# A change to a kernel

A Trainium2 kernel in raw Bass. Each change is traced through the code before it is run; then its result is given, and at the end why.

## The inputs

The reference program's inputs, by name, type and shape:

~~~text
x: float32 [16, 128, 256]
ctx_1024: float32 [16, 128, 256]
g_xattn: float32 [1]
g_ffn: float32 [1]
L0_xattn_wq: float32 [256, 256]
L0_xattn_bq: float32 [256]
L0_xattn_wk: float32 [256, 256]
L0_xattn_bk: float32 [256]
L0_xattn_wv: float32 [256, 256]
L0_xattn_bv: float32 [256]
L0_xattn_wo: float32 [256, 256]
L0_xattn_bo: float32 [256]
L0_ffn_ln_gamma: float32 [256]
L0_ffn_ln_beta: float32 [256]
L0_ffn_Wr: float32 [8, 256]
L0_ffn_W12: float32 [8, 2048, 256]
L0_ffn_W3: float32 [8, 256, 1024]
~~~

## The kernel

This version passes the check below. Parts that the changes do not touch are left out, as marked.

~~~python
from contextlib import ExitStack
import concourse.bass as bass
from concourse import mybir
F32 = mybir.dt.float32
F32R = mybir.dt.float32r
BF16 = mybir.dt.bfloat16
F16 = mybir.dt.float16
I32 = mybir.dt.int32
U32 = mybir.dt.uint32
ALU = mybir.AluOpType
ACT = mybir.ActivationFunctionType
AX_X = mybir.AxisListType.X
P = 128
SEQS, T, D = 16, 128, 256
H, HD = 16, 16
DC = D // P
SB = 2
XCUT = (0, 2, 6, 11, 16)
NSB = SEQS // SB
GH = 4
GPS = H // GH
NG = SB * GPS
E, K, FF = 8, 2, 1024
TOKENS = SEQS * T
CAP = -(-(-(-TOKENS * K * 5 // 4)) // E)
CT = CAP // P
ROW = D + E + 1
CHUNKS = ((0, 384), (384, 256))
FT = FF // P
CT0 = CHUNKS[0][1] // P
UNIT = 2048
NU = 3
VW = 3 * HD + 2
NEG = -3.0e38
PSCALE = 16384.0
EPS = 1e-5
CLAMP = 10000.0
CONSTS = 11 + 3 * E - 1
HR = P // HD
KM = 16 * HR // 2
LATE = 1.0e6
def gated_block(nc, x, ctxT, gates, biases, wqT, wkT, wvT, woT, bo, gamma, beta, wrT, w12T, w3T, out):
    with ExitStack() as top:
        def sem(name):
            return top.enter_context(nc.semaphore(name))
        def sb(stack, name, shape, dt):
            return stack.enter_context(nc.sbuf_tensor(name, shape, dt))
        buf = nc.dram_tensor("expert_rows", (E * CAP, ROW), F32).ap()
# ... lines 49 to 54 left out
        pa = ExitStack()
# ... lines 56 to 60 left out
        ve_all = sb(pa, "ve_all", [P, SEQS], F32)
        xn1 = sb(pa, "xn1", [P, SB, D], F32)
        cT = [sb(pa, f"cT{i}", [P, DC, SB * T], F32) for i in range(2)]
        xT = sb(pa, "xT", [P, DC, SB * T], F32)
        qT = sb(pa, "qT", [P, DC, SB * T], F32)
        q2 = [sb(pa, f"q2_{i}", [P, 2, DC, SB * T], F32R) for i in range(2)]
        kT = sb(pa, "kT", [P, DC, SB * T], F32)
        k2 = sb(pa, "k2", [P, 2, DC, SB * T], F32R)
        vf = sb(pa, "vf", [P, SB, D], F32)
        vr = vf
        V3 = [sb(pa, f"V3_{i}", [P, SB, H, VW], BF16) for i in range(2)]
        nm = [sb(pa, f"nm{i}", [P, GH], F32) for i in range(2)]
        p32 = [sb(pa, f"p32_{i}", [P, GH, T], F32) for i in range(2)]
        pT = [sb(pa, f"pT{i}", [P, 2, GH, T], F16) for i in range(2)]
        osum = sb(pa, "osum", [P, 8, HD], F32)
        orec = sb(pa, "orec", [P, 8], F32)
        oN = sb(pa, "oN", [P, D], F32)
        oT = sb(pa, "oT", [P, DC, T], F32)
        xbo = [sb(pa, f"xbo{i}", [P, SB, D], F32) for i in range(2)]
        wq = sb(pa, "wq", [P, DC, D], F32)
        wk = sb(pa, "wk", [P, DC, D], F32)
        wv = sb(pa, "wv", [P, DC, D], F32)
        wo = sb(pa, "wo", [P, DC, D], F32)
        wr = sb(pa, "wr", [P, DC, E], F32)
        bqkv = sb(pa, "bqkv", [P, 3, DC], F32)
        bq4 = sb(pa, "bq4", [P, DC], F32)
        bob = sb(pa, "bob", [P, D], F32)
        tbo = sb(pa, "tbo", [P, D], F32)
        gab = sb(pa, "gab", [P, D], F32)
        beb = sb(pa, "beb", [P, D], F32)
        gate = sb(pa, "gate", [P, 2], F32)
        tg = sb(pa, "tg", [P, 2], F32)
        identb = sb(pa, "identb", [P, P], BF16)
        causal = sb(pa, "causal", [P, GH, T], BF16)
        before = sb(pa, "before", [P, P], BF16)
        onesb = sb(pa, "onesb", [P, P], BF16)
        iota_i = sb(pa, "iota_i", [P, 2, E], I32)
        iota8 = sb(pa, "iota8", [P, E], F32)
        ebase = sb(pa, "ebase", [P, E], F32)
        tokid = sb(pa, "tokid", [P, SEQS], I32)
        padrow = sb(pa, "padrow", [P, CT, ROW], F32)
        zrow = sb(pa, "zrow", [P, D], F32)
        mhalf = sb(pa, "mhalf", [P, SEQS], F32)
        xr = [sb(pa, f"xr{i}", [P, SB, ROW], F32) for i in range(2)]
        xnT = sb(pa, "xnT", [P, DC, SB * T], F32)
        st2 = sb(pa, "st2", [P, SB, 6], F32)
        mv2 = sb(pa, "mv2", [P, SB, 2], F32)
        lnv = sb(pa, "lnv", [P, SB], F32)
        lnr = sb(pa, "lnr", [P, SB], F32)
        lgc = sb(pa, "lgc", [P, SB, E], F32)
        lgs = sb(pa, "lgs", [P, SB, E], F32)
        lex = sb(pa, "lex", [P, SB, E], F32)
        lsm = sb(pa, "lsm", [P, SB], F32)
        lse = sb(pa, "lse", [P, SB], F32)
        lrc = sb(pa, "lrc", [P, SB], F32)
        prob = sb(pa, "prob", [P, SB, E], F32)
        top8 = sb(pa, "top8", [P, SB, 8], F32)
        topi = sb(pa, "topi", [P, SB, 8], U32)
        pick = sb(pa, "pick", [P, K, SB, E], F32)
        member = sb(pa, "member", [P, SB, E], BF16)
        seen = sb(pa, "seen", [P, E], BF16)
        seen_add = sb(pa, "seen_add", [P, E], F32)
        late = sb(pa, "late", [P, SB, E], F32)
        slot0 = sb(pa, "slot0", [P, SB, E], F32)
        slot = sb(pa, "slot", [P, SB, E], F32)
        pslot = sb(pa, "pslot", [P, K, SB, E], F32)
        two_e = sb(pa, "two_e", [P, E], F32)
        many = sb(pa, "many", [P, E], F32)
        many_e = sb(pa, "many_e", [P, E], F32)
        flagf = sb(pa, "flagf", [P, 1], F32)
        lower = sb(pa, "lower", [P, E, E], F32)
        many_l = sb(pa, "many_l", [P, E, E], F32)
        pastf = sb(pa, "pastf", [P, E], F32)
        slotu = [sb(pa, f"slotu{i}", [P, K * SB], U32) for i in range(2)]
        pa.close()
        pc = top
        wh0 = sb(pc, "wh0", [P, NU, UNIT], F32R)
        wl0 = sb(pc, "wl0", [P, NU, UNIT], F32R)
        wh1 = sb(pc, "wh1", [P, NU, UNIT], F32R)
        wl1 = sb(pc, "wl1", [P, NU, UNIT], F32R)
        bXh = [sb(pc, f"bXh{i}", [P, DC, CAP], F32R) for i in range(2)]
        bXl = [sb(pc, f"bXl{i}", [P, DC, CAP], F32R) for i in range(2)]
        hH = [sb(pc, f"hH{c}", [P, FT, w], F32R) for c, (_, w) in enumerate(CHUNKS)]
        hL = [sb(pc, f"hL{c}", [P, FT, w], F32R) for c, (_, w) in enumerate(CHUNKS)]
        sil = [sb(pc, f"sil{i}", [P, 384], F32) for i in range(2)]
        hF = [sb(pc, f"hF{i}", [P, 384], F32) for i in range(2)]
        ysc = [sb(pc, f"ysc{i}", [P, CT, D], F32) for i in range(2)]
        Wh, Wl = [wh0, wh1], [wl0, wl1]
        bank = [top.enter_context(nc.psum_tensor(f"bank{i}", [P, 512], F32)) for i in range(8)]
        S, Tb, O = bank[0:2], bank[2:4], bank[4:6]
        Xo, Xp = bank[6], bank[7]
        K0, Q0 = bank[4:6]
        Gb, Ub, Yb, Xc = bank[0:2], bank[2:4], bank[4:6], bank[6:8]
        ld_x = [sem(f"ld_x{i}") for i in range(len(XCUT) - 1)]
        ld_ctx = [sem(f"ld_ctx{i}") for i in range(2)]
        ld_wq, ld_wk, ld_wv, ld_wo, ld_wr = (sem(n) for n in ("ld_wq", "ld_wk", "ld_wv", "ld_wo", "ld_wr"))
        ld_b, ld_g, ld_c = sem("ld_b"), sem("ld_g"), sem("ld_c")
        ld_pad, st_x2 = sem("ld_pad"), sem("st_x2")
        ld_st = [sem(f"ld_st{i}") for i in range(2)]
        ld_rows = [sem(f"ld_rows{i}") for i in range(2)]
        ld_rows_rest = sem("ld_rows_rest")
        const_mem, pool_chain = sem("const_mem"), sem("pool_chain")
        pad_ok, ident_ok, const_ok, bias_ok = sem("pad_ok"), sem("ident_ok"), sem("const_ok"), sem("bias_ok")
        gates_ok, pool_ln1, pool_xbo = sem("gates_ok"), sem("pool_ln1"), sem("pool_xbo")
        dve_st, dve_mv1, dve_xn1 = sem("dve_st"), sem("dve_mv1"), sem("dve_xn1")
        pool_xc, pool_xn1 = sem("pool_xc"), sem("pool_xn1")
        pe_xT, act_xT, pe_q, act_q, pe_k, act_kT = (sem(n) for n in ("pe_xT", "act_xT", "pe_q", "act_q", "pe_k", "act_kT"))
        act_q32, act_k32, pool_kl, pool_ql = (sem(n) for n in ("act_q32", "act_k32", "pool_kl", "pool_ql"))
        km_zero, ld_km = [sem("km_zero0"), sem("km_zero1")], [sem("ld_km0"), sem("ld_km1")]
        pe_v, pe_bo, dve_bo, act_vf, act_v1, pool_vr, act_v2, pool_v3 = (sem(n) for n in ("pe_v", "pe_bo", "dve_bo", "act_vf", "act_v1", "pool_vr", "act_v2", "pool_v3"))
        pe_s, dve_max, act_exp = (sem(n) for n in ("pe_s", "dve_max", "act_exp"))
        pe_t, act_hi, dve_lo, pe_pv, dve_os, dve_rec, dve_on = (sem(n) for n in ("pe_t", "act_hi", "dve_lo", "pe_pv", "dve_os", "dve_rec", "dve_on"))
        pe_oT, act_oT, pe_y, dve_x2 = (sem(n) for n in ("pe_oT", "act_oT", "pe_y", "dve_x2"))
        dve_st2, dve_mv2, pool_rs2, pool_xg, pool_xr, dve_xg, dve_xr, pool_tok = (sem(n) for n in (
            "dve_st2", "dve_mv2", "pool_rs2", "pool_xg", "pool_xr", "dve_xg", "dve_xr", "pool_tok"))
        pe_x2T, act_x2T, pe_lg, dve_lg, dve_r, dve_c, act_ex = (sem(n) for n in ("pe_x2T", "act_x2T", "pe_lg", "dve_lg", "dve_r", "dve_c", "act_ex"))
        pool_sent = sem("pool_sent")
        dve_lgs, dve_mem, dve_wp, pe_rk, dve_rk, dve_idx = (sem(n) for n in ("dve_lgs", "dve_mem", "dve_wp", "pe_rk", "dve_rk", "dve_idx"))
# ... lines 179 to 188 left out
        R_CHAIN = 4
        C_CHAIN = 3
        R_SLOT = 5
        PIECES = 12
        QW = UNIT // 4
        def more_rows(flags, e):
            return ((flags >> e) & 1) > 0
        def x_tile(i):
            return x_all[:, bass.ds(i * D, D)]
        block = top.enter_context(nc.Block())
        @block.sync
        def _(sp):
            def load_x(s):
                a, b = XCUT[s], XCUT[s + 1]
                sp.dma_start(xv[:, a:b, :], xrows[:, a:b, :]).then_inc(ld_x[s], 16)
            def load_w(dst, src, done):
                sp.dma_start(dst[:, :, :], src.rearrange("(c p) o -> p c o", p=P)).then_inc(done, 16)
            def load_ctx(n, par):
                sp.dma_start(cT[par][:, :, :], ctxT[:, bass.ds(n * SB * T, SB * T)].rearrange("(c p) t -> p c t", p=P))\
                  .then_inc(ld_ctx[par], 16)
            def load_stage(u, src):
                sp.dma_start(stage[u % 2][:, :], src).then_inc(ld_st[u % 2], 16)
# ... lines 211 to 222 left out
            def spread_keys(n, par):
                sp.wait_ge(pool_kl, n + 1)
                for a in range(HR):
                    r = slice(a * HD, (a + 1) * HD)
                    sp.dma_start(kM[par][r, :, a:H:HR, :].bitcast(F32), k2[r, :, :, :].bitcast(F32)).then_inc(ld_km[a // GH], 16)
            def pad(experts):
                for e in experts:
                    sp.dma_start(buf[e * CAP:(e + 1) * CAP, :].rearrange("(j p) w -> p j w", p=P),
                                 padrow[:, :, :]).then_inc(ld_pad, 16)
# ... lines 232 to 238 left out
            def store_x2(n):
                sp.wait_ge(dve_x2, SB * n + SB)
                sp.dma_start(out[0:TOKENS, :].rearrange("(i p) d -> p i d", p=P)[:, bass.ds(n * SB, SB), :],
                             x_all[:, bass.ds(n * SB * D, SB * D)].rearrange("p (i d) -> p i d", d=D)).then_inc(st_x2, 16)
            def turn(n, par):
                sp.wait_ge(pe_v, n - 1)
                load_ctx(n, par)
                if isinstance(n, int) and n == 2:
                    pad(range(E // 2, E))
                    sp.dma_start(out[TOKENS:TOKENS + CAP, :].rearrange("(j p) d -> p j d", p=P),
                                 zrow[:, :].unsqueeze(1).to_broadcast([P, CT, D])).then_inc(ld_pad, 16)
                spread_keys(n, par)
                store_x2(n - 2)
# ... lines 252 to 260 left out
            def w3_piece(e):
                return w3T[e].rearrange("(f p) d -> p f d", p=P)
            def load_rows(e, par):
                sp.dma_start(rows[par][:, :, :], buf[bass.ds(e * CAP, CAP), :].rearrange("(c p) w -> p c w", p=P))\
                  .then_inc(ld_rows[par], 16)
# ... lines 266 to 287 left out
            def fetch(e, par):
                if isinstance(e, int) and e < 2:
                    load_rows(e, par)
                    load_weights(e, par, (0, 1, 2))
                else:
                    load_weights(e, par, (0, 1))
                    sp.wait_ge(expert_added, e - 1)
                    load_rows(e, par)
                    load_weights(e, par, (2,))
# ... lines 297 to 301 left out
        def _(pool):
            chained = [0]
            def then(ins):
                chained[0] += 1
                ins.then_inc(pool_chain, 1)
                pool.wait_ge(pool_chain, chained[0])
# ... lines 308 to 314 left out
            pool.iota(iota_i[:, 0, :], pattern=[[1, E]], base=0, channel_multiplier=0).then_inc(const_mem, 1)
            pool.iota(iota_i[:, 1, :], pattern=[[CAP, E]], base=0, channel_multiplier=0).then_inc(const_mem, 1)
            pool.wait_ge(const_mem, 9)
            pool.affine_select(out=ident32[:, :], in_=ident32[:, :], compare_op=ALU.not_equal, fill=1.0, base=0,
                               pattern=[[-1, P]], channel_multiplier=1).then_inc(ident_ok, 1)
            pool.iota(padrow[:, :, D + E].bitcast(I32), pattern=[[P, CT]], base=TOKENS, channel_multiplier=1).then_inc(pad_ok, 1)
            def keys_low(n):
                pool.wait_ge(act_kT, n + 1)
                pool.tensor_tensor(k2[:, 1, :, :], kT[:, :, :], k2[:, 0, :, :].bitcast(F32), ALU.subtract).then_inc(pool_kl, 1)
            def queries_low(n, par):
                pool.wait_ge(act_q, n + 1)
                pool.tensor_tensor(q2[par][:, 1, :, :], qT[:, :, :], q2[par][:, 0, :, :].bitcast(F32), ALU.subtract).then_inc(pool_ql, 1)
            def rstd1(a, b):
                pool.wait_ge(dve_mv1, b)
                then(pool.tensor_scalar(ve_all[:, a:b], mv_all[:, a:b, 1], EPS, None, ALU.add))
                pool.tensor_tensor(rs_all[:, a:b], ve_all[:, a:b], mhalf[:, a:b], ALU.pow).then_inc(pool_ln1, 1)
# ... lines 331 to 337 left out
            pool.wait_ge(ld_b, 16)
            pool.tensor_scalar(bq4[:, :], bqkv[:, 0, :], HD ** -0.5, None, ALU.mult).then_inc(bias_ok, 1)
            pool.memset(onesb[:, :], 1.0).then_inc(const_ok, 1)
            pool.memset(seen[:, :], 0.0).then_inc(const_ok, 1)
            for v3 in V3:
                pool.memset(v3[:, :, :, 3 * HD:3 * HD + 1], 1.0).then_inc(const_ok, 1)
                pool.memset(v3[:, :, :, 3 * HD + 1:VW], 0.0).then_inc(const_ok, 1)
            for e in range(E):
                pool.memset(two_e[:, e:e + 1], float(2 ** e)).then_inc(const_ok, 1)
            pool.tensor_copy(iota8[:, :], iota_i[:, 0, :]).then_inc(const_ok, 1)
            pool.tensor_copy(ebase[:, :], iota_i[:, 1, :]).then_inc(const_ok, 1)
# ... lines 349 to 356 left out
            def values_rest(n, par):
                pool.wait_ge(act_v1, n + 1)
                pool.tensor_tensor(vr[:, :, :].rearrange(vh, d=HD), vf[:, :, :].rearrange(vh, d=HD), V3[par][:, :, :, 0:HD], ALU.subtract)\
                    .then_inc(pool_vr, 1)
            def values_third(n, par):
                pool.wait_ge(act_v2, n + 1)
                pool.tensor_tensor(V3[par][:, :, :, 2 * HD:3 * HD], vr[:, :, :].rearrange(vh, d=HD), V3[par][:, :, :, HD:2 * HD], ALU.subtract)\
                    .then_inc(pool_v3, 1)
            def residual(n, par, prev1):
                if prev1:
                    pool.wait_ge(dve_x2, SB * n - SB)
                pool.tensor_tensor(xbo[par][:, :, :], x_all[:, bass.ds(n * SB * D, SB * D)].rearrange("p (i d) -> p i d", d=D),
                                   tbo[:, :].unsqueeze(1).to_broadcast([P, SB, D]), ALU.add).then_inc(pool_xbo, 1)
            def normalize_inputs(n):
                pool.wait_ge(pe_xT, n)
                seqs = bass.ds(n * SB, SB)
                pool.tensor_tensor(xn1[:, :, :], x_all[:, bass.ds(n * SB * D, SB * D)].rearrange("p (i d) -> p i d", d=D),
                                   mv_all[:, seqs, 0].unsqueeze(2).to_broadcast([P, SB, D]), ALU.subtract).then_inc(pool_xc, 1)
                pool.wait_ge(pool_xc, n - 1)
                pool.tensor_tensor(xn1[:, :, :], xn1[:, :, :], rs_all[:, seqs].unsqueeze(2).to_broadcast([P, SB, D]), ALU.mult)\
                    .then_inc(pool_xn1, 1)
            def norm2(m, j):
                i = SB * m + j
                pool.wait_ge(dve_mv2, i + 1).then_inc(pool_passed, 1)
                pool.tensor_scalar(lnv[:, j:j + 1], mv2[:, j, 1:2], 1.0 + EPS, EPS * EPS, ALU.mult, ALU.add).then_inc(pool_rs2, 1)
                pool.wait_ge(pool_rs2, 2 * i + 1)
                pool.tensor_tensor(lnr[:, j:j + 1], lnv[:, j:j + 1], mhalf[:, 0:1], ALU.pow).then_inc(pool_rs2, 1)
            def normalize2(m, mpar, j, reuse):
                i = SB * m + j
                if j == 0 and reuse is not None:
                    pool.wait_ge(scattered[mpar], 16 * K * SB * reuse)
                r = xr[mpar][:, j, 0:D]
                pool.tensor_tensor(r, x_tile(i), mv2[:, j, 0:1].to_broadcast([P, D]), ALU.subtract).then_inc(pool_xg, 1)
                pool.wait_ge(pool_rs2, 2 * i + 2)
                pool.wait_ge(pool_xg, 3 * i + 1)
                pool.tensor_tensor(r, r, lnr[:, j:j + 1].to_broadcast([P, D]), ALU.mult).then_inc(pool_xg, 1)
                pool.wait_ge(pool_xg, 3 * i + 2)
                pool.tensor_tensor(r, r, gab[:, :], ALU.mult).then_inc(pool_xg, 1)
                pool.wait_ge(pool_xg, 3 * i + 3)
                pool.tensor_tensor(r, r, beb[:, :], ALU.add).then_inc(pool_xr, 1)
            def token_numbers(m, mpar):
                if isinstance(m, int) and m == NSB - 1:
                    pool.wait_ge(dve_xr, SB).then_inc(pool_passed, 1)
                pool.tensor_copy(xr[mpar][:, :, D + E:ROW].bitcast(I32), tokid[:, bass.ds(m * SB, SB)].unsqueeze(2)).then_inc(pool_tok, 1)
            def dispatch(m, mpar):
                pool.wait_ge(pool_tok, m + 1).then_inc(pool_passed, 1)
                pool.wait_ge(dve_wp, m + 1).then_inc(pool_passed, 1)
                pool.wait_ge(dve_idx, m + 1).then_inc(pool_passed, 1)
                for r in range(K):
                    for j in range(SB):
                        c = r * SB + j
                        pool.indirect_dma_start(out=buf, out_offset=bass.IndirectOffsetOnAxis(slotu[mpar][:, c:c + 1], 0),
                                                in_=xr[mpar][:, j, :], in_offset=None, bounds_check=E * CAP - 1,
                                                oob_is_err=False).then_inc(scattered[mpar], 16)
            def body(n, par, prev1, prev2, cur, nxt, nxt2, reuse):
                if cur:
# ... lines 413 to 461 left out
            def add_tile(e, par, c, done):
                pool.wait_ge(dve_ysc, CT * e + c + 1).then_inc(pool_passed, 1)
                pool.indirect_dma_start(out=out, out_offset=bass.IndirectOffsetOnAxis(rows[par][:, c, D + E:ROW].bitcast(U32), 0),
                                        in_=ysc[par][:, c, :], in_offset=None, bounds_check=TOKENS + CAP - 1,
                                        oob_is_err=True, compute_op=ALU.add).then_inc(done, 16)
            def add_rows(e, par):
                for c in range(CT0):
                    add_tile(e, par, c, added)
                before_e = pool.value_load(past[0:1, bass.ds(e, 1)], min_val=0, max_val=E - 1)
                with pool.If(more_rows(flags, e)):
                    for c in range(CT0, CT):
                        add_tile(e, par, c, added2)
                    pool.wait_ge(added, 16 * CT0 * (e + 1)).then_inc(pool_passed, 1)
                    pool.wait_ge(added2, 16 * (CT - CT0) * (before_e + 1)).then_inc(expert_added, 1)
                with pool.Else():
                    pool.wait_ge(added, 16 * CT0 * (e + 1)).then_inc(expert_added, 1)
# ... lines 478 to 484 left out
        def _(act):
            act.dma_start(gate[:, :], gates.partition_broadcast(P)).then_inc(ld_g, 16)
            act.dma_start(bqkv[:, :, :], biases).then_inc(ld_b, 16)
            def exps_of_logits(m):
                act.wait_ge(dve_lgs, m + 1)
                act.activation(lex[:, :, :], lgs[:, :, :], ACT.Exp).then_inc(act_ex, 1)
            def x2_columns(m, bank):
                act.wait_ge(pe_x2T, m + 1)
                act.activation(xnT[:, :, :], bank[:, :].rearrange("p (c t) -> p c t", c=DC), ACT.Copy).then_inc(act_x2T, 1)
            def input_columns(n):
                act.wait_ge(pe_xT, n + 1)
                act.activation(xT[:, :, :], Xp[:, :].rearrange("p (c t) -> p c t", c=DC), ACT.Copy).then_inc(act_xT, 1)
            def queries(n, par, bank, prev1):
                act.wait_ge(pe_q, n + 1)
                if prev1:
                    act.wait_ge(pool_ql, n)
                for t in range(DC):
                    act.activation(qT[:, t, :], bank[:, t * SB * T:(t + 1) * SB * T], ACT.Identity,
                                   bias=bq4[:, t:t + 1], scale=HD ** -0.5).then_inc(act_q32, 1)
                act.wait_ge(act_q32, DC * (n + 1))
                act.activation(q2[par][:, 0, :, :], qT[:, :, :], ACT.Copy).then_inc(act_q, 1)
            def keys(n, bank, prev1):
                act.wait_ge(pe_k, n + 1)
                if prev1:
                    act.wait_ge(pool_kl, n)
                for t in range(DC):
                    act.activation(kT[:, t, :], bank[:, t * SB * T:(t + 1) * SB * T], ACT.Identity, bias=bqkv[:, 1, t:t + 1])\
                       .then_inc(act_k32, 1)
                if prev1:
                    for half in ld_km:
                        act.wait_ge(half, KM * n)
                act.wait_ge(act_k32, DC * (n + 1))
                act.activation(k2[:, 0, :, :], kT[:, :, :], ACT.Copy).then_inc(act_kT, 1)
            def values(n, bank):
                act.wait_ge(pe_v, n + 1)
                act.activation(vf[:, :, :], bank[:, :].rearrange("p (b d) -> p b d", d=D), ACT.Copy).then_inc(act_vf, 1)
            def values1(n, par):
                act.wait_ge(act_vf, n + 1)
                act.activation(V3[par][:, :, :, 0:HD], vf[:, :, :].rearrange("p b (h d) -> p b h d", d=HD), ACT.Copy).then_inc(act_v1, 1)
            def values2(n, par):
                act.wait_ge(pool_vr, n + 1)
                act.activation(V3[par][:, :, :, HD:2 * HD], vr[:, :, :].rearrange("p b (h d) -> p b h d", d=HD), ACT.Copy).then_inc(act_v2, 1)
            def output_columns(i, bank):
                act.wait_ge(pe_oT, i + 1)
                act.activation(oT[:, :, :], bank[:, 0:D].rearrange("p (c t) -> p c t", c=DC), ACT.Copy).then_inc(act_oT, 1)
            def exps(G, g, early):
                act.wait_ge(dve_max, G + 1)
                if not early:
                    act.wait_ge(pe_t, G - 1)
                for h in range(GH):
                    ins = act.activation(p32[g % 2][:, h, :], S[g % 2][:, h * T:(h + 1) * T], ACT.Exp, bias=nm[g % 2][:, h:h + 1])
                ins.then_inc(act_exp, 1)
            def high_probs(G, g, early):
                act.wait_ge(pe_t, G + 1)
                if not early:
                    act.wait_ge(pe_pv, G - 1)
                act.activation(pT[g % 2][:, 0, :, :], Tb[g % 2][:, :].rearrange("p (h t) -> p h t", h=GH), ACT.Copy, scale=PSCALE).then_inc(act_hi, 1)
            def body(n, par, prev1, prev2, cur, nxt):
                for g in range(NG):
                    G = NG * n + g
# ... lines 545 to 568 left out
            act.wait_ge(ld_g, 16)
            act.activation(tg[:, :], gate[:, :], ACT.Tanh).then_inc(gates_ok, 1)
            act.wait_ge(ld_b, 16)
            keys(0, K0, False)
# ... lines 573 to 577 left out
            act.activation(kM[1][:, 1, :, :].rearrange("p h (a t) -> p (h a) t", t=P),
                           ident32[:, :].unsqueeze(1).to_broadcast([P, 2 * H, P]), ACT.Copy, scale=0.0).then_inc(km_zero[1], 1)
            values2(0, 0)
            body(0, 0, False, False, True, True)
# ... lines 582 to 596 left out
            def stage_uses(i, par, k):
                s = (par + k) % 2
                return 3 * i + sum(1 for pp_, kk in ((0, 0), (0, 1), (0, 2), (1, 0), (1, 1), (1, 2))
                                   if (pp_ + kk) % 2 == s and (pp_, kk) <= (par, k))
            def high(i, par, q12):
                k, q = q12 // 4, q12 % 4
                s = (par + k) % 2
                if q == 0:
                    act.wait_ge(ld_st[s], 16 * stage_uses(i, par, k))
                act.activation(Wh[par][:, k, q * QW:(q + 1) * QW], stage[s][:, q * QW:(q + 1) * QW], ACT.Copy)\
                    .then_inc(act_wh, 1)
            def rows_high(e, par, a):
                c, d = a // 2, a % 2
                o, w = CHUNKS[c]
                act.wait_ge(pe_bT, 4 * e + a + 1)
                act.activation(bXh[par][:, d, o:o + w], Xc[a % 2][:, 0:w], ACT.Copy).then_inc(act_bh, 1)
            def hidden_high(e, j):
                c, f = j // FT, j % FT
                w = CHUNKS[c][1]
                act.wait_ge(dve_h, 16 * e + j + 1)
                act.activation(hH[c][:, f, :], hF[j % 2][:, 0:w], ACT.Copy).then_inc(act_hh, 1)
# ... lines 618 to 672 left out
        def _(dve):
            def stats1(a, b):
                for i in range(a, b):
                    if i in XCUT:
                        dve.wait_ge(ld_x[XCUT.index(i)], 16)
                    dve.bn_stats(st_all[:, i, :], xv[:, i, :]).then_inc(dve_st, 1)
                for i in range(a, b):
                    dve.wait_ge(dve_st, i + 1)
                    dve.bn_aggr(mv_all[:, i, :], st_all[:, i, :]).then_inc(dve_mv1, 1)
            def normalize_inputs(n):
                if not (isinstance(n, int) and n == 0):
                    dve.wait_ge(pe_xT, n)
                for j in range(SB):
                    i = SB * n + j
                    dve.tensor_scalar(xn1[:, j, :], x_tile(i), mv_all[:, bass.ds(i, 1), 0], rs_all[:, bass.ds(i, 1)],
                                      ALU.subtract, ALU.mult).then_inc(dve_xn1, 1)
            def stats2(m, j):
                i = SB * m + j
                dve.wait_ge(dve_x2, i + 1)
                dve.bn_stats(st2[:, j, :], x_tile(i)).then_inc(dve_st2, 1)
                dve.wait_ge(dve_st2, i + 1).then_inc(dve_passed, 1)
                dve.bn_aggr(mv2[:, j, :], st2[:, j, :]).then_inc(dve_mv2, 1)
            def normalize2(j):
                m, mpar = NSB - 1, (NSB - 1) % 2
                i = SB * m + j
                dve.wait_ge(pool_rs2, 2 * i + 2)
                if j == 0:
                    dve.wait_ge(scattered[mpar], 16 * K * SB * (m // 2))
                r = xr[mpar][:, j, 0:D]
                dve.scalar_tensor_tensor(r, x_tile(i), mv2[:, j, 0:1], gab[:, :], ALU.subtract, ALU.mult).then_inc(dve_xg, 1)
                dve.wait_ge(dve_xg, j + 1)
                dve.scalar_tensor_tensor(r, r, lnr[:, j:j + 1], beb[:, :], ALU.mult, ALU.add).then_inc(dve_xr, 1)
            def clip_logits(m, bank):
                dve.wait_ge(pe_lg, m + 1)
                dve.tensor_scalar(lgc[:, :, :], bank[:, 0:SB * E].rearrange("p (j e) -> p j e", e=E), -CLAMP, CLAMP, ALU.max, ALU.min)\
                   .then_inc(dve_lg, 1)
            def sort_logits(m):
                dve.wait_ge(dve_lg, m + 1).then_inc(dve_passed, 1)
                for j in range(SB):
                    ins = dve.max(top8[:, j, :], lgc[:, j, :])
                ins.then_inc(dve_c, 1)
            def shift_logits(m):
                dve.wait_ge(dve_c, C_CHAIN * m + 1)
                dve.tensor_tensor(lgs[:, :, :], lgc[:, :, :], top8[:, :, 0:1].to_broadcast([P, SB, E]), ALU.subtract)\
                   .then_inc(dve_lgs, 1)
            def sum_exps(m):
                dve.wait_ge(act_ex, m + 1)
                dve.tensor_reduce(lsm[:, :], lex[:, :, :], AX_X, ALU.add).then_inc(dve_r, 1)
            def guard_sum(m):
                dve.wait_ge(dve_r, R_CHAIN * m + 1)
                dve.tensor_scalar(lse[:, :], lsm[:, :], 1e-12, None, ALU.add).then_inc(dve_r, 1)
            def invert_sum(m):
                dve.wait_ge(dve_r, R_CHAIN * m + 2)
                dve.reciprocal(lrc[:, :], lse[:, :]).then_inc(dve_r, 1)
            def expert_probs(m):
                dve.wait_ge(dve_r, R_CHAIN * m + 3)
                dve.tensor_tensor(prob[:, :, :], lex[:, :, :], lrc[:, :].unsqueeze(2).to_broadcast([P, SB, E]), ALU.mult).then_inc(dve_r, 1)
            def sort_experts(m):
                dve.wait_ge(dve_c, C_CHAIN * m + 1).then_inc(dve_passed, 1)
                for j in range(SB):
                    ins = dve.max_index(topi[:, j, :], top8[:, j, :], lgc[:, j, :])
                ins.then_inc(dve_c, 1)
            def pick_experts(m):
                dve.wait_ge(dve_c, C_CHAIN * m + 2)
                dve.tensor_tensor(pick[:, :, :, :], iota8[:, :].unsqueeze(1).unsqueeze(1).to_broadcast([P, K, SB, E]),
                                  topi[:, :, 0:K].rearrange("p j r -> p r j").unsqueeze(3).to_broadcast([P, K, SB, E]), ALU.is_equal).then_inc(dve_c, 1)
            def members(m):
                dve.wait_ge(dve_c, C_CHAIN * m + 3)
                dve.tensor_tensor(member[:, :, :], pick[:, 0, :, :], pick[:, 1, :, :], ALU.add).then_inc(dve_mem, 1)
            def gate_columns(m, mpar):
                dve.wait_ge(dve_r, R_CHAIN * m + 4)
                dve.tensor_scalar(xr[mpar][:, :, D:D + E], prob[:, :, :], tg[:, 1:2], None, ALU.mult).then_inc(dve_wp, 1)
            def shifted_logits(m, bank):
                clip_logits(m, bank)
                sort_logits(m)
                shift_logits(m)
            def all_probs(m, mpar):
                sum_exps(m)
                guard_sum(m)
                invert_sum(m)
                expert_probs(m)
                gate_columns(m, mpar)
            def choose_experts(m):
                sort_experts(m)
                pick_experts(m)
                members(m)
            def slots(m, mpar, bank, probs_between=False):
                dve.wait_ge(pe_rk, m + 1)
                rk = bank[:, 0:SB * E].rearrange("p (j e) -> p j e", e=E)
                dve.tensor_scalar(late[:, :, :], rk, float(CAP), LATE, ALU.is_ge, ALU.mult).then_inc(dve_rk, 1)
                dve.tensor_tensor(slot0[:, :, :], rk, ebase[:, :].unsqueeze(1).to_broadcast([P, SB, E]), ALU.add).then_inc(dve_rk, 1)
                dve.tensor_reduce(seen_add[:, :], member[:, :, :].rearrange("p j e -> p e j"), AX_X, ALU.add).then_inc(dve_rk, 1)
                if probs_between:
                    invert_sum(m)
                dve.wait_ge(dve_rk, R_SLOT * m + 3)
                dve.tensor_tensor(slot[:, :, :], slot0[:, :, :], late[:, :, :], ALU.add).then_inc(dve_rk, 1)
                dve.tensor_tensor(seen[:, :], seen[:, :], seen_add[:, :], ALU.add)
                if probs_between:
                    expert_probs(m)
                dve.wait_ge(dve_rk, R_SLOT * m + 4)
                dve.tensor_tensor(pslot[:, :, :, :], pick[:, :, :, :], slot[:, :, :].unsqueeze(1).to_broadcast([P, K, SB, E]), ALU.mult)\
                   .then_inc(dve_rk, 1)
                if probs_between:
                    gate_columns(m, mpar)
                dve.wait_ge(dve_rk, R_SLOT * m + 5)
                with nc.allow_low_precision(reason="whole numbers, one of the eight summands is not zero"):
                    dve.tensor_reduce(slotu[mpar][:, :].rearrange("p (r j) -> p r j", j=SB), pslot[:, :, :, :], AX_X, ALU.add).then_inc(dve_idx, 1)
            def largest(G, g):
                dve.wait_ge(pe_s, G + 1)
                dve.tensor_reduce(nm[g % 2][:, :], S[g % 2][:, :].rearrange("p (h t) -> p h t", t=T), AX_X, ALU.max, negate=True)\
                   .then_inc(dve_max, 1)
            def low_probs(G, g):
                dve.wait_ge(act_hi, G + 1)
                dve.scalar_tensor_tensor(pT[g % 2][:, 1, :, :], Tb[g % 2][:, :].rearrange("p (h t) -> p h t", h=GH), PSCALE,
                                         pT[g % 2][:, 0, :, :], ALU.mult, ALU.subtract).then_inc(dve_lo, 1)
            def heads_out(kk, k, early):
                ob = O[k % 2][:, 0:8 * VW].rearrange("p (h w) -> p h w", w=VW)
                dve.wait_ge(pe_pv, 2 * kk + 2)
                if not early:
                    dve.wait_ge(dve_on, kk)
                dve.tensor_reduce(osum[:, :, :], ob[:, :, 0:3 * HD].rearrange("p h (c d) -> p h d c", d=HD), AX_X, ALU.add)\
                   .then_inc(dve_os, 1)
                dve.reciprocal(orec[:, :], ob[:, :, 3 * HD]).then_inc(dve_rec, 1)
                dve.wait_ge(dve_os, kk + 1)
                dve.wait_ge(dve_rec, kk + 1)
                return ob
            def heads_scale(kk, k, seq_before):
                if k % 2 == 0 and seq_before is not None:
                    dve.wait_ge(pe_oT, seq_before + 1)
                dve.tensor_tensor(oN[:, (k % 2) * P:(k % 2 + 1) * P].rearrange("p (h d) -> p h d", d=HD), osum[:, :, :],
                                  orec[:, :].unsqueeze(2).to_broadcast([P, 8, HD]), ALU.mult).then_inc(dve_on, 1)
            def gated(n, par, b, bank):
                i = SB * n + b
                dve.wait_ge(pe_y, i + 1)
                dve.wait_ge(pool_xbo, n + 1)
                dve.scalar_tensor_tensor(x_tile(i), bank[:, 0:D], tg[:, 0:1], xbo[par][:, b, :], ALU.mult, ALU.add).then_inc(dve_x2, 1)
            def body(half, par, prev1, prev2, prev3, cur, nxt):
                n = 2 * half + par
                HPS = 2 * SB
                for g in range(NG):
                    G = NG * n + g
                    routed = n - 2 if prev2 else None
                    if g in (2, 6) and prev1:
                        gated(n - 1, 1 - par, g // 4, Xo)
                    if g == 4 and prev2:
                        clip_logits(routed, Xo)
# ... lines 819 to 855 left out
            def zero_keys(par, part, half):
                dve.tensor_scalar(kM[par][:, part, half * H // 2:(half + 1) * H // 2, :].rearrange("p h (a t) -> p (h a) t", t=P),
                                  ident32[:, :].unsqueeze(1).to_broadcast([P, H, P]), 0.0, None, ALU.mult).then_inc(km_zero[par], 1)
            dve.wait_ge(ident_ok, 1)
            zero_keys(0, 0, 0)
# ... lines 861 to 872 left out
            dve.wait_ge(pe_bo, 1)
            dve.tensor_tensor(bob[:, :], bob[:, :], Tb[0][:, 0:D], ALU.add).then_inc(dve_bo, 1)
            dve.wait_ge(const_ok, CONSTS)
            dve.wait_ge(gates_ok, 1)
# ... lines 877 to 907 left out
            dve.wait_ge(pe_cnt, 1)
            dve.tensor_scalar(many[:, :], Xo[:, 0:E], float(CHUNKS[0][1]), None, ALU.is_gt).then_inc(dve_cnt, 1)
            dve.wait_ge(dve_cnt, 1)
            dve.tensor_tensor(many_e[:, :], many[:, :], two_e[:, :], ALU.mult).then_inc(dve_cnt, 1)
            dve.wait_ge(dve_cnt, 2)
            dve.tensor_reduce(flagf[:, :], many_e[:, :], AX_X, ALU.add).then_inc(dve_cnt, 1)
            dve.wait_ge(dve_cnt, 3)
            dve.tensor_copy(flag[:, :], flagf[:, :]).then_inc(flag_ok, 1)
            dve.tensor_tensor(many_l[:, :, :], many[:, :].unsqueeze(1).to_broadcast([P, E, E]), lower[:, :, :], ALU.mult).then_inc(dve_cnt, 1)
            dve.wait_ge(dve_cnt, 4)
            dve.tensor_reduce(pastf[:, :], many_l[:, :, :], AX_X, ALU.add).then_inc(dve_cnt, 1)
            dve.wait_ge(dve_cnt, 5)
            dve.tensor_copy(past[:, :], pastf[:, :]).then_inc(flag_ok, 1)
            def stage_uses(i, par, k):
                s = (par + k) % 2
                return 3 * i + sum(1 for pp_, kk in ((0, 0), (0, 1), (0, 2), (1, 0), (1, 1), (1, 2))
                                   if (pp_ + kk) % 2 == s and (pp_, kk) <= (par, k))
            def low(i, par, q12):
                k, q = q12 // 4, q12 % 4
                s = (par + k) % 2
                if q == 0:
                    dve.wait_ge(ld_st[s], 16 * stage_uses(i, par, k))
                dve.wait_ge(act_wh, PIECES * (2 * i + par) + q12 + 1)
                cols = slice(q * QW, (q + 1) * QW)
                dve.tensor_tensor(Wl[par][:, k, cols], stage[s][:, cols], Wh[par][:, k, cols].bitcast(F32), ALU.subtract)\
                   .then_inc(dve_wl, 1)
            def rows_low(e, par, a):
                c, d = a // 2, a % 2
                o, w = CHUNKS[c]
                dve.wait_ge(act_bh, 4 * e + a + 1)
                dve.tensor_tensor(bXl[par][:, d, o:o + w], Xc[a % 2][:, 0:w], bXh[par][:, d, o:o + w].bitcast(F32), ALU.subtract)\
                   .then_inc(dve_bl, 1)
# ... lines 940 to 946 left out
            def steps(i, par, c, last, first):
                e = 2 * i + par
                w = CHUNKS[c][1]
                for f in range(FT + 1):
                    j = c * FT + f
                    if f < FT:
                        dve.wait_ge(act_sil, 16 * e + j + 1)
                        if not first or j >= 2:
                            dve.wait_ge(act_hh, 16 * e + j - 1)
                            dve.wait_ge(dve_hl, 16 * e + j - 1)
                        dve.tensor_tensor(hF[j % 2][:, 0:w], sil[j % 2][:, 0:w], Ub[j % 2][:, 0:w], ALU.mult).then_inc(dve_h, 1)
                    if f >= 1:
                        jj = j - 1
# ... lines 960 to 971 left out
            def weigh(e, par, t, first):
                if t == 0 and not (isinstance(e, int) and e < 2):
                    dve.wait_ge(expert_added, e - 1)
                dve.wait_ge(pe_out, CT * e + t + 1)
                dve.tensor_scalar(ysc[par][:, t, :], Yb[(par + t) % 2][:, 0:D], rows[par][:, t, bass.ds(D + e, 1)], None, ALU.mult)\
                   .then_inc(dve_ysc, 1)
# ... lines 978 to 1011 left out
        def _(pe):
            def input_columns(n, first, second):
                if first or second:
                    pe.wait_ge(dve_xn1, SB * n + SB)
                else:
                    pe.wait_ge(pool_xn1, n - 1)
                if not first:
                    pe.wait_ge(act_vf, n)
                for c in range(DC):
                    for j in range(SB):
                        ins = nc.tensor.transpose(Xp[:, (c * SB + j) * T:(c * SB + j + 1) * T], xn1[:, j, c * P:(c + 1) * P], ident32[:, :])
                ins.then_inc(pe_xT, 1)
            def queries(n, bank):
                pe.wait_ge(act_xT, n + 1)
                if bank is Xp:
                    pe.wait_ge(act_k32, DC * (n + 1))
                for t in range(DC):
                    for c in range(DC):
                        ins = nc.tensor.matmul(bank[:, t * SB * T:(t + 1) * SB * T], wq[:, c, t * P:(t + 1) * P], xT[:, c, :],
                                               start=(c == 0), stop=(c == DC - 1))
                ins.then_inc(pe_q, 1)
            def keys(n, par, bank, use):
                pe.wait_ge(ld_ctx[par], 16 * use)
                if bank is Xp:
                    pe.wait_ge(act_xT, n + 1)
                for t in range(DC):
                    for c in range(DC):
                        ins = nc.tensor.matmul(bank[:, t * SB * T:(t + 1) * SB * T], wk[:, c, t * P:(t + 1) * P], cT[par][:, c, :],
                                               start=(c == 0), stop=(c == DC - 1))
                ins.then_inc(pe_k, 1)
            def values(n, par, bank):
                for b in range(SB):
                    for c in range(DC):
                        ins = nc.tensor.matmul(bank[:, b * D:(b + 1) * D], cT[par][:, c, b * T:(b + 1) * T], wv[:, c, :],
                                               start=(c == 0), stop=(c == DC - 1))
                ins.then_inc(pe_v, 1)
            def x2_columns(m, mpar, bank):
                if isinstance(m, int) and m == NSB - 1:
                    pe.wait_ge(dve_xr, SB)
                else:
                    pe.wait_ge(pool_xr, SB * m + SB)
                for c in range(DC):
                    for j in range(SB):
                        ins = nc.tensor.transpose(bank[:, (c * SB + j) * T:(c * SB + j + 1) * T], xr[mpar][:, j, c * P:(c + 1) * P], ident32[:, :])
                ins.then_inc(pe_x2T, 1)
            def logits(m, bank):
                pe.wait_ge(act_x2T, m + 1)
                for j in range(SB):
                    for c in range(DC):
                        ins = nc.tensor.matmul(bank[:, j * E:(j + 1) * E], xnT[:, c, j * T:(j + 1) * T], wr[:, c, :],
                                               start=(c == 0), stop=(c == DC - 1))
                ins.then_inc(pe_lg, 1)
            def ranks(m, bank):
                pe.wait_ge(dve_mem, m + 1)
                rk = bank[:, 0:SB * E].rearrange("p (j e) -> p j e", e=E)
                nc.tensor.matmul(rk, before[:, :], member[:, :, :], start=True, stop=False)
                for j in range(1, SB):
                    nc.tensor.matmul(rk[:, j:SB, :], onesb[:, :], member[:, 0:SB - j, :], start=False, stop=False)
                nc.tensor.matmul(rk, onesb[:, :], seen[:, :].unsqueeze(1).to_broadcast([P, SB, E]), start=False, stop=True)\
                    .then_inc(pe_rk, 1)
# ... lines 1072 to 1085 left out
            def prob_columns(G, g, early):
                pe.wait_ge(act_exp, G + 1)
                if isinstance(G, int) and G == 0:
                    pe.wait_ge(dve_bo, 1)
                if not early:
                    pe.wait_ge(dve_lo, G - 1)
                for h in range(GH):
                    ins = nc.tensor.transpose(Tb[g % 2][:, h * T:(h + 1) * T], p32[g % 2][:, h, :], ident32[:, :])
                ins.then_inc(pe_t, 1)
            def weigh_values(G, g, n, par, early):
# ... lines 1096 to 1098 left out
                if g % 2 == 0 and not early:
                    pe.wait_ge(dve_on, 2 * SB * n + k - 1)
                pe.wait_ge(dve_lo, G + 1)
                for h in range(GH):
# ... lines 1103 to 1107 left out
            def output_columns(i, bank):
                pe.wait_ge(dve_on, 2 * i + 2)
                for c in range(DC):
                    ins = nc.tensor.transpose(bank[:, c * T:(c + 1) * T], oN[:, c * P:(c + 1) * P], ident32[:, :])
                ins.then_inc(pe_oT, 1)
            def project_out(i, bank):
                pe.wait_ge(act_oT, i + 1)
                for c in range(DC):
                    ins = nc.tensor.matmul(bank[:, 0:D], oT[:, c, :], wo[:, c, :], start=(c == 0), stop=(c == DC - 1))
                ins.then_inc(pe_y, 1)
            def body(n, par, prev1, prev2, prev3, cur, nxt, use):
                for g in range(NG):
                    G = NG * n + g
# ... lines 1121 to 1156 left out
                    if g == 0 and prev1:
                        if prev3:
                            pe.wait_ge(dve_rk, 5 * (n - 3) + 2)
                        elif prev2:
                            pe.wait_ge(dve_x2, SB * (n - 1))
# ... lines 1162 to 1164 left out
            def keep_running(bank, n):
                for _ in range(n):
                    nc.tensor.transpose(bank[:, 0:P], ident32[:, :], ident32[:, :])
# ... lines 1168 to 1193 left out
            G = NG * NSB
# ... lines 1195 to 1200 left out
            weigh_values(G - 2, NG - 2, NSB - 1, 1, False)
            pe.wait_ge(dve_rk, 5 * (NSB - 3) + 2)
            x2_columns(NSB - 2, 0, Xo)
            weigh_values(G - 1, NG - 1, NSB - 1, 1, False)
# ... lines 1205 to 1218 left out
            def rows_columns(e, par, use, a):
                if a == 0:
                    pe.wait_ge(ld_rows[par], 16 * use)
                c, d = a // 2, a % 2
                o, w = CHUNKS[c]
                if isinstance(e, int) and e == 0 and a < 2:
                    pe.wait_ge(dve_cnt, 1)
                else:
                    pe.wait_ge(dve_bl, 4 * e + a - 1)
                for t in range(w // P):
                    ins = nc.tensor.transpose(Xc[a % 2][:, t * P:(t + 1) * P], rows[par][:, o // P + t, d * P:(d + 1) * P], ident32[:, :])
                ins.then_inc(pe_bT, 1)
            def three(out_ap, parts, start, stop):
                (ah, al), (bh, bl) = parts
                nc.tensor.matmul(out_ap, ah, bh, start=start, stop=False)
                nc.tensor.matmul(out_ap, ah, bl, start=False, stop=False)
                return nc.tensor.matmul(out_ap, al, bh, start=False, stop=stop)
# ... lines 1236 to 1263 left out
            def down(e, par, c, t, parts):
                o = t * P - CHUNKS[c][0]
                for f in parts:
                    if t in (0, CT0):
                        pe.wait_ge(dve_hl, 16 * e + FT * c + f + 1)
                    ins = three(Yb[(par + t) % 2][:, 0:D],
                                ((hH[c][:, f, o:o + P], hL[c][:, f, o:o + P]),
                                 (Wh[par][:, DC, f * D:(f + 1) * D], Wl[par][:, DC, f * D:(f + 1) * D])), f == 0, f == FT - 1)
                if FT - 1 in parts:
                    ins.then_inc(pe_out, 1)
            def output_bank(e, t, first):
                if not first or t >= 2:
                    pe.wait_ge(dve_ysc, CT * e + t - 1)
# ... lines 1277 to 1306 left out
def kernel(**inputs):
# ... lines 1308 to 1327 left out
    for name, v in ops.items():
        v = _np.ascontiguousarray(v)
        arrays[f"in_{name}"] = v
        args.append(nc.dram_tensor(f"in_{name}", v.shape, _mybir.dt.from_np(v.dtype), kind="ExternalInput").ap())
    args.append(nc.dram_tensor("out_tokens", (TOKENS + CAP, D), _mybir.dt.float32, kind="ExternalOutput").ap())
# ... lines 1333 to 1336 left out
~~~

## The check

Each version is built for the chip and then run in the instruction-level simulator with its race detector on. The run must end, and the outputs must be finite and agree with the reference within bounds. A version can fail by a data race, a semaphore race, a deadlock, NaN or inf, wrong values, a read of memory that it has not written, or a refusal by the build. The simulator fills memory that was never written with NaN and refuses most reads of bytes that still belong to an earlier tile.

## Change 1, to the kernel above

~~~diff
--- before.py
+++ after.py
@@ -73,7 +73,6 @@
         p32 = [sb(pa, f"p32_{i}", [P, GH, T], F32) for i in range(2)]
         pT = [sb(pa, f"pT{i}", [P, 2, GH, T], F16) for i in range(2)]
         osum = sb(pa, "osum", [P, 8, HD], F32)
-        orec = sb(pa, "orec", [P, 8], F32)
         oN = sb(pa, "oN", [P, D], F32)
         oT = sb(pa, "oT", [P, DC, T], F32)
         xbo = [sb(pa, f"xbo{i}", [P, SB, D], F32) for i in range(2)]
@@ -110,17 +109,13 @@
         lgc = sb(pa, "lgc", [P, SB, E], F32)
         lgs = sb(pa, "lgs", [P, SB, E], F32)
         lex = sb(pa, "lex", [P, SB, E], F32)
-        lsm = sb(pa, "lsm", [P, SB], F32)
         lse = sb(pa, "lse", [P, SB], F32)
-        lrc = sb(pa, "lrc", [P, SB], F32)
-        prob = sb(pa, "prob", [P, SB, E], F32)
         top8 = sb(pa, "top8", [P, SB, 8], F32)
         topi = sb(pa, "topi", [P, SB, 8], U32)
         pick = sb(pa, "pick", [P, K, SB, E], F32)
         member = sb(pa, "member", [P, SB, E], BF16)
         seen = sb(pa, "seen", [P, E], BF16)
         seen_add = sb(pa, "seen_add", [P, E], F32)
-        late = sb(pa, "late", [P, SB, E], F32)
         slot0 = sb(pa, "slot0", [P, SB, E], F32)
         slot = sb(pa, "slot", [P, SB, E], F32)
         pslot = sb(pa, "pslot", [P, K, SB, E], F32)
@@ -150,6 +145,11 @@
         S, Tb, O = bank[0:2], bank[2:4], bank[4:6]
         Xo, Xp = bank[6], bank[7]
         K0, Q0 = bank[4:6]
+        FREE = 8 * VW
+        orec = [O[i][:, FREE:FREE + 8] for i in range(2)]
+        small = O[0][:, FREE + 8:FREE + 8 + 2 * SB * E + 2 * SB]
+        late, prob = (small[:, i * SB * E:(i + 1) * SB * E].rearrange("p (j e) -> p j e", e=E) for i in range(2))
+        lsm, lrc = (small[:, 2 * SB * E + i * SB:2 * SB * E + (i + 1) * SB] for i in range(2))
         Gb, Ub, Yb, Xc = bank[0:2], bank[2:4], bank[4:6], bank[6:8]
         ld_x = [sem(f"ld_x{i}") for i in range(len(XCUT) - 1)]
         ld_ctx = [sem(f"ld_ctx{i}") for i in range(2)]
@@ -717,16 +717,16 @@
                    .then_inc(dve_lgs, 1)
             def sum_exps(m):
                 dve.wait_ge(act_ex, m + 1)
-                dve.tensor_reduce(lsm[:, :], lex[:, :, :], AX_X, ALU.add).then_inc(dve_r, 1)
+                dve.tensor_reduce(lsm, lex[:, :, :], AX_X, ALU.add).then_inc(dve_r, 1)
             def guard_sum(m):
                 dve.wait_ge(dve_r, R_CHAIN * m + 1)
-                dve.tensor_scalar(lse[:, :], lsm[:, :], 1e-12, None, ALU.add).then_inc(dve_r, 1)
+                dve.tensor_scalar(lse[:, :], lsm, 1e-12, None, ALU.add).then_inc(dve_r, 1)
             def invert_sum(m):
                 dve.wait_ge(dve_r, R_CHAIN * m + 2)
-                dve.reciprocal(lrc[:, :], lse[:, :]).then_inc(dve_r, 1)
+                dve.reciprocal(lrc, lse[:, :]).then_inc(dve_r, 1)
             def expert_probs(m):
                 dve.wait_ge(dve_r, R_CHAIN * m + 3)
-                dve.tensor_tensor(prob[:, :, :], lex[:, :, :], lrc[:, :].unsqueeze(2).to_broadcast([P, SB, E]), ALU.mult).then_inc(dve_r, 1)
+                dve.tensor_tensor(prob, lex[:, :, :], lrc.unsqueeze(2).to_broadcast([P, SB, E]), ALU.mult).then_inc(dve_r, 1)
             def sort_experts(m):
                 dve.wait_ge(dve_c, C_CHAIN * m + 1).then_inc(dve_passed, 1)
                 for j in range(SB):
@@ -741,7 +741,7 @@
                 dve.tensor_tensor(member[:, :, :], pick[:, 0, :, :], pick[:, 1, :, :], ALU.add).then_inc(dve_mem, 1)
             def gate_columns(m, mpar):
                 dve.wait_ge(dve_r, R_CHAIN * m + 4)
-                dve.tensor_scalar(xr[mpar][:, :, D:D + E], prob[:, :, :], tg[:, 1:2], None, ALU.mult).then_inc(dve_wp, 1)
+                dve.tensor_scalar(xr[mpar][:, :, D:D + E], prob, tg[:, 1:2], None, ALU.mult).then_inc(dve_wp, 1)
             def shifted_logits(m, bank):
                 clip_logits(m, bank)
                 sort_logits(m)
@@ -759,13 +759,13 @@
             def slots(m, mpar, bank, probs_between=False):
                 dve.wait_ge(pe_rk, m + 1)
                 rk = bank[:, 0:SB * E].rearrange("p (j e) -> p j e", e=E)
-                dve.tensor_scalar(late[:, :, :], rk, float(CAP), LATE, ALU.is_ge, ALU.mult).then_inc(dve_rk, 1)
+                dve.tensor_scalar(late, rk, float(CAP), LATE, ALU.is_ge, ALU.mult).then_inc(dve_rk, 1)
                 dve.tensor_tensor(slot0[:, :, :], rk, ebase[:, :].unsqueeze(1).to_broadcast([P, SB, E]), ALU.add).then_inc(dve_rk, 1)
                 dve.tensor_reduce(seen_add[:, :], member[:, :, :].rearrange("p j e -> p e j"), AX_X, ALU.add).then_inc(dve_rk, 1)
                 if probs_between:
                     invert_sum(m)
                 dve.wait_ge(dve_rk, R_SLOT * m + 3)
-                dve.tensor_tensor(slot[:, :, :], slot0[:, :, :], late[:, :, :], ALU.add).then_inc(dve_rk, 1)
+                dve.tensor_tensor(slot[:, :, :], slot0[:, :, :], late, ALU.add).then_inc(dve_rk, 1)
                 dve.tensor_tensor(seen[:, :], seen[:, :], seen_add[:, :], ALU.add)
                 if probs_between:
                     expert_probs(m)
@@ -792,7 +792,7 @@
                     dve.wait_ge(dve_on, kk)
                 dve.tensor_reduce(osum[:, :, :], ob[:, :, 0:3 * HD].rearrange("p h (c d) -> p h d c", d=HD), AX_X, ALU.add)\
                    .then_inc(dve_os, 1)
-                dve.reciprocal(orec[:, :], ob[:, :, 3 * HD]).then_inc(dve_rec, 1)
+                dve.reciprocal(orec[k % 2], ob[:, :, 3 * HD]).then_inc(dve_rec, 1)
                 dve.wait_ge(dve_os, kk + 1)
                 dve.wait_ge(dve_rec, kk + 1)
                 return ob
@@ -800,7 +800,7 @@
                 if k % 2 == 0 and seq_before is not None:
                     dve.wait_ge(pe_oT, seq_before + 1)
                 dve.tensor_tensor(oN[:, (k % 2) * P:(k % 2 + 1) * P].rearrange("p (h d) -> p h d", d=HD), osum[:, :, :],
-                                  orec[:, :].unsqueeze(2).to_broadcast([P, 8, HD]), ALU.mult).then_inc(dve_on, 1)
+                                  orec[k % 2].unsqueeze(2).to_broadcast([P, 8, HD]), ALU.mult).then_inc(dve_on, 1)
             def gated(n, par, b, bank):
                 i = SB * n + b
                 dve.wait_ge(pe_y, i + 1)
~~~

### Trace

1. Hunks in order.
   - Hunk 1 drops SBUF `orec` [P,8].
   - Hunk 2 drops SBUF `lsm`, `lrc`, `prob` and `late`.
   - Hunk 3 defines views in PSUM. `FREE` is 8 * VW. `orec[i]` lies in `O[i]`. `small` lies in `O[0]` and is split into `late`, `prob`, `lsm`, `lrc`.
   - Hunk 4 points `sum_exps`, `guard_sum`, `invert_sum`, `expert_probs` at the views.
   - Hunk 5 does so for `gate_columns`.
   - Hunk 6 does so for `slots`, on `late`.
   - Hunks 7 and 8 do so for `heads_out` and `heads_scale`, on `orec[k % 2]`.
   - No semaphore or wait changes.

2. Indices. VW = 3*16+2 = 50, so FREE = 400. `orec[i]` is columns 400:408. `small` is 408:408+32+4 = 408:444. `late` is small[0:16], `prob` small[16:32], `lsm` small[32:34], `lrc` small[34:36]. The bank has 512 fp32 columns, so all fits. `ob` takes 0:400, so no column is shared with the weighted values. SBUF only shrinks.

3. Operand rules. Every moved buffer is F32, so the 4-byte PSUM write rule holds. The Trainium skill's PSUM page allows VectorE one tensor input from PSUM.
   - `expert_probs`: `lex` is SBUF, `lrc` is PSUM.
   - The `slot` add: `slot0` is SBUF, `late` is PSUM.
   - `heads_scale`: `osum` is SBUF, `orec` is PSUM.
   - `gate_columns`: `prob` is PSUM, the pointer scalar `tg` is SBUF.
   - `late` reads only `rk`; `reciprocal(orec[k % 2], ob[...])` reads only `ob`.

   One PSUM input each. No GpSimd, DMA or TensorE instruction among the printed lines names a moved buffer.

4. Writers before readers. `lsm` is written by `sum_exps` and read after `dve_r` R_CHAIN*m+1. `lrc` is written by `invert_sum` and read after R_CHAIN*m+3. `prob` is read after R_CHAIN*m+4. `late` is read after R_SLOT*m+3. `orec[k % 2]` is written in `heads_out`, which waits `dve_rec` kk+1. No read comes before its write.

5. Does a matmul with start in `O[0]` erase these values? A start clears written-bits over the bank, not data, and VectorE writes leave the bits alone. The values survive. What remains is access to the same bank at the same time: the PSUM page says any two of TensorE, VectorE and ScalarE on one bank and quadrant at once collide, disjoint columns included. All these tensors span 128 partitions, so all quadrants are shared.

6. `orec` under that rule. `heads_out(kk, k)` waits `pe_pv` 2*kk+2, so both groups of the pair have written `O[k % 2]`. The next user of that bank is pair kk+2. With k counting pairs in a turn, its first group waits `pe.wait_ge(dve_on, 2 * SB * n + k - 1)`.
   - First guarded trip: n = 0, k = 2 waits 1, so `heads_scale(0)` has read `orec[0]`.
   - Middle: n = 3, k = 1 waits 12, covering kk = 11, the last user of `O[1]`.
   - Last: n = 7, k = 3 waits 30, covering kk = 29.

   The old wait thus spans the new accesses of `orec`, since the scale that raises `dve_on` is its last reader.

7. `small` under that rule. It always sits in `O[0]` = bank4, whatever k is. PE writes bank4 for pairs k = 0 and k = 2 of each turn, groups 0, 1, 4 and 5. The start of those writes is gated by `pe.wait_ge(dve_on, ...)` and `pe.wait_ge(dve_lo, G + 1)`. Is either tied to the routing instructions? `dve_on` is raised by `heads_scale` and `dve_lo` by `low_probs`. Routing raises `dve_r`, `dve_rk`, `dve_wp`, and the printed parts of `weigh_values` wait on none of these.

8. Could queue order close it? A routing access is kept off PE only if DVE runs it after the `heads_out` of an even pair, with its `pe_pv` wait, and before the `low_probs` of the first group of the next even pair. After `low_probs` of group 4, `dve_lo` is raised and PE may write bank4 while DVE proceeds; the same holds after group 0. Any `sum_exps`, `guard_sum`, `invert_sum`, `expert_probs`, `gate_columns` or `slots` issued there, before the next `heads_out`, is unordered with those matmuls. The exact placement in DVE `body` is partly left out.

9. What the printed lines say about the placement. `clip_logits(routed, Xo)` is at g == 4 with `routed = n - 2`. After it come `shift_logits`, the ACT `exps_of_logits`, the `dve_r` chain of four, and `gate_columns`. In parallel `members` feeds PE `ranks`, and `slots` follows. At g == 0 of a turn with `prev3`, PE waits `dve_rk, 5 * (n - 3) + 2`, the `late` and `slot0` of the batch clipped at g == 4 one turn before. Thus routing of one batch runs from g == 4 to about the next turn's start.

10. PE's position in that span. The tail runs `weigh_values(G - 2, ...)`, then the `dve_rk` wait, then `weigh_values(G - 1, ...)`, which suggests the weighted values trail by some groups. If so, groups 4 and 5 write bank4 around the end of the turn, inside the routing span. Middle turn n = 4: batch 2 is clipped at g == 4, and its exps and sums come next. Keeping every access safe this way would need each routing instruction that names a `small` view placed in such a narrow window. The separate small functions look spread over the trips instead; that is an inference.

11. Remaining places. `Yb` is also bank[4:6], but expert work on DVE follows routing, and PE's first expert transpose waits `dve_cnt` 1. `K0` and `Q0` use banks 4 and 5 in the first batch, before any routing. Calls of `keep_running` are left out; a filler transpose into bank4 during last-batch routing would be another conflict, not judged. DVE-only waits are unchanged, so no new deadlock or semaphore race appears.

12. Weighing. Shapes, operand rules, data survival and `orec` close, the last by the `dve_on` wait. The `small` views share bank4 with the weighted-value matmuls, and the printed waits are not seen to order every such pair; the rest hangs on the placement in `body`, which is partly left out. The forecast is an unordered PSUM bank access between VectorE routing and TensorE in `O[0]`, with a pass possible if that placement falls wholly in the window.

Verdict before the run: it fails with a data race (chance of passing: 20 in 100).

### Result

The version failed with a data race.

~~~text
PsumBankConflict: PSUM bank conflict (core 0): DVE WRITE(bank4) and the earlier PE WRITE(bank4) both use PSUM bank 4, partitions 0-31, and nothing orders them: the earlier instruction is PE instruction #416 and engine DVE is only synchronized with PE instructions through #402.
Prior Instruction I-5332 :  PE Matmult out=[dt.float32@bank4_set+350:[[512, 128], [1, 50]]] in=[dt.bfloat16@V3_0_set+350:[[1600, 128], [1, 50]], dt.float16@pT1_set+896:[[1024, 128], [1, 128]]] start_tensor_calc=False stop_tensor_calc=True tile_size=(128, 128) tile_position=(0, 0)  update:S[pe_pv]++1
Current Instruction I-2835 : DVE TensorReduce wait:S[act_ex]>=1 out=[dt.float32@bank4_set+440:[[512, 128], [1, 2]]] in=[dt.float32@lex_set:[[16, 128], [8, 2], [1, 8]]] op=AluOpType.add axis=AxisListType.X  update:S[dve_r]++1
~~~

## Why change 1 failed

Another version passed the same check. Against the failing version (the hunks that bear on the fault; 2 others are left out):

~~~diff
--- before.py
+++ after.py
@@ -109,13 +109,17 @@
         lgc = sb(pa, "lgc", [P, SB, E], F32)
         lgs = sb(pa, "lgs", [P, SB, E], F32)
         lex = sb(pa, "lex", [P, SB, E], F32)
+        lsm = sb(pa, "lsm", [P, SB], F32)
         lse = sb(pa, "lse", [P, SB], F32)
+        lrc = sb(pa, "lrc", [P, SB], F32)
+        prob = sb(pa, "prob", [P, SB, E], F32)
         top8 = sb(pa, "top8", [P, SB, 8], F32)
         topi = sb(pa, "topi", [P, SB, 8], U32)
         pick = sb(pa, "pick", [P, K, SB, E], F32)
         member = sb(pa, "member", [P, SB, E], BF16)
         seen = sb(pa, "seen", [P, E], BF16)
         seen_add = sb(pa, "seen_add", [P, E], F32)
+        late = sb(pa, "late", [P, SB, E], F32)
         slot0 = sb(pa, "slot0", [P, SB, E], F32)
         slot = sb(pa, "slot", [P, SB, E], F32)
         pslot = sb(pa, "pslot", [P, K, SB, E], F32)
@@ -145,11 +149,7 @@
         S, Tb, O = bank[0:2], bank[2:4], bank[4:6]
         Xo, Xp = bank[6], bank[7]
         K0, Q0 = bank[4:6]
-        FREE = 8 * VW
-        orec = [O[i][:, FREE:FREE + 8] for i in range(2)]
-        small = O[0][:, FREE + 8:FREE + 8 + 2 * SB * E + 2 * SB]
-        late, prob = (small[:, i * SB * E:(i + 1) * SB * E].rearrange("p (j e) -> p j e", e=E) for i in range(2))
-        lsm, lrc = (small[:, 2 * SB * E + i * SB:2 * SB * E + (i + 1) * SB] for i in range(2))
+        orec = [O[i][:, 8 * VW:8 * VW + 8] for i in range(2)]
         Gb, Ub, Yb, Xc = bank[0:2], bank[2:4], bank[4:6], bank[6:8]
         ld_x = [sem(f"ld_x{i}") for i in range(len(XCUT) - 1)]
         ld_ctx = [sem(f"ld_ctx{i}") for i in range(2)]
@@ -717,16 +717,16 @@
                    .then_inc(dve_lgs, 1)
             def sum_exps(m):
                 dve.wait_ge(act_ex, m + 1)
-                dve.tensor_reduce(lsm, lex[:, :, :], AX_X, ALU.add).then_inc(dve_r, 1)
+                dve.tensor_reduce(lsm[:, :], lex[:, :, :], AX_X, ALU.add).then_inc(dve_r, 1)
             def guard_sum(m):
                 dve.wait_ge(dve_r, R_CHAIN * m + 1)
-                dve.tensor_scalar(lse[:, :], lsm, 1e-12, None, ALU.add).then_inc(dve_r, 1)
+                dve.tensor_scalar(lse[:, :], lsm[:, :], 1e-12, None, ALU.add).then_inc(dve_r, 1)
             def invert_sum(m):
                 dve.wait_ge(dve_r, R_CHAIN * m + 2)
-                dve.reciprocal(lrc, lse[:, :]).then_inc(dve_r, 1)
+                dve.reciprocal(lrc[:, :], lse[:, :]).then_inc(dve_r, 1)
             def expert_probs(m):
                 dve.wait_ge(dve_r, R_CHAIN * m + 3)
-                dve.tensor_tensor(prob, lex[:, :, :], lrc.unsqueeze(2).to_broadcast([P, SB, E]), ALU.mult).then_inc(dve_r, 1)
+                dve.tensor_tensor(prob[:, :, :], lex[:, :, :], lrc[:, :].unsqueeze(2).to_broadcast([P, SB, E]), ALU.mult).then_inc(dve_r, 1)
             def sort_experts(m):
                 dve.wait_ge(dve_c, C_CHAIN * m + 1).then_inc(dve_passed, 1)
                 for j in range(SB):
~~~

The change put `small` into `O[0]`, which is bank4, at columns 408:444. `sum_exps` then writes `lsm`, columns 440:442, matching `bank4_set+440` with two elements. Its only wait is `dve.wait_ge(act_ex, m + 1)`; the message shows `S[act_ex]>=1`, so m = 0. That wait follows ScalarE's exponentials and does not reach this weighted-value matmul. PE instruction #416, a matmul into columns 350:400 of bank4, is later than #402, the last PE instruction DVE was synchronized with. The columns are disjoint, but the checker orders by bank and quadrant.

The repair's SBUF allocations of `lsm`, `lrc`, `prob` and `late`, with the matching accesses, take routing out of bank4, which cures the conflict. `orec` stays in PSUM: it is written after `dve.wait_ge(pe_pv, 2 * kk + 2)`, and the bank's next pair waits `pe.wait_ge(dve_on, 2 * SB * n + k - 1)`, raised by the instruction that reads `orec`.

The message names the unordered use of one bank, and the rule behind it is in the Trainium skill's PSUM page: two engines on one bank and quadrant at once raise PSUM_COLLISION, disjoint columns included, and colliding VectorE writes are mostly dropped. A chip would be harmed whenever the two overlap in time (not run).

The trace in hindsight. Steps 7 and 8 decided it: `small` always sits in bank4, and the routing waits do not follow the matmuls into it. Step 6 is borne out by the repair, which keeps `orec` in PSUM and passes. Step 8 claims too much with "only if" and with "is unordered" for every routing function. TensorE completes its matmuls in order, so a VectorE wait on the increment of any later PE matmul or transpose, such as `dve.wait_ge(pe_rk, m + 1)` in `slots` or `pe_s` in `largest`, also orders VectorE after the earlier matmuls into bank4. The message counts in this way, with DVE synchronized through PE instruction #402. For `sum_exps` no such wait reached #416, so the forecast stands. Recounted: VW 50, columns 400:408 and 408:444, `dve_on` thresholds 1, 12 and 30. Steps 8 to 10 rested partly on the left-out `body`; step 10 marked its spread of functions as an inference, and the result settles the doubt: `sum_exps` of the first batch does meet an unordered matmul. The `keep_running` doubt of step 11 stays open for the failing version, though the passing one has no routing values in bank4.

To carry over. When scratch values move into spare columns of a PSUM bank that TensorE writes, check each new access for a wait against every matmul into that bank and quadrant, since disjoint columns still conflict. A view tied to the bank's own handshake, as `orec` is, can be safe where an unrelated chain such as the routing one is not.
